# A change to a kernel

A Trainium2 kernel in raw Bass. Each change is traced through the code before it is run; then its result is given, and at the end why.

## The inputs

From the reference program:

~~~python
kernel_name = 'mk_adj_resnorm_d2_adj_r2_0b7c56'
~~~

The reference program's inputs, by name, type and shape:

~~~text
x: float32 [64, 128, 128]
adj: int32 [64, 128, 128]
nodemask: float32 [64, 128]
L0_gnn_W_fwd: float32 [128, 128]
L0_gnn_W_bwd: float32 [128, 128]
L0_gnn_W_loop: float32 [128, 128]
L0_gnn_Wg_fwd: float32 [128, 128]
L0_gnn_Wg_bwd: float32 [128, 128]
L0_gnn_Wg_loop: float32 [128, 128]
L0_gnn_b_fwd: float32 [39, 128]
L0_gnn_b_bwd: float32 [39, 128]
L0_gnn_b_loop: float32 [1, 128]
L0_gnn_bg_fwd: float32 [39, 128]
L0_gnn_bg_bwd: float32 [39, 128]
L0_gnn_bg_loop: float32 [1, 128]
L1_gnn_W: float32 [128, 128]
L1_gnn_a: float32 [256]
~~~

## The kernel

This version passes the check below. Parts that the changes do not touch are left out, as marked.

~~~python
import concourse.bass as bass
from concourse import mybir
from contextlib import ExitStack
F32 = mybir.dt.float32
BF16 = mybir.dt.bfloat16
I32 = mybir.dt.int32
ALU = mybir.AluOpType
ACT = mybir.ActivationFunctionType
X_AXIS = mybir.AxisListType.X
B, N, D = 64, 128, 128
G = 4
GROUPS = B // G
RING = 4
AGES = 5
RELATIONS = 39
EPS = 1e-5
SLOPE = 0.2
MASKED = -2.0 ** 126
FLOOR = -1e30
TINY = 1e-30
PARTS = 3
TERMS = PARTS * G * 2
class Group:
    def __init__(self, quad, offset, live=True):
        self.quad, self.offset, self.live = quad, offset, live
        self.slot = offset % RING
        self.half = offset % 2
        self.done = RING * quad + offset + 1
        self.loads = 16 * (quad + offset // RING + 1)
        self.stores = 16 * (2 * quad + offset // 2 + 2)
    def back(self, n):
        return Group(self.quad, self.offset - n)
def steps(engine, quad0, body):
    def step(quad, j, k):
        groups = []
        for age in range(AGES):
            live = k is None or 0 <= k - age < GROUPS
            groups.append(Group(quad, j - age, live))
        body(*groups)
    for k in range(RING):
        step(quad0, k, k)
    with engine.Fori(quad0 + 1, quad0 + GROUPS // RING) as quad:
        for j in range(RING):
            step(quad, j, None)
    for j in range(AGES - 1):
        step(quad0 + GROUPS // RING, j, GROUPS + j)
def wait_reuse(engine, semaphore, count):
    if not isinstance(count, int) or count > 0:
        engine.wait_ge(semaphore, count)
def gnn_kernel(nc, x_both, adj, w_loop, wT_loop, wgT_loop, b_loop, bg_loop, w_dir, wT_dir, wgT_dir, rel_bias,
               w_att, wT_att, a_att, identity, selectors, out):
    extra_dram = nc.dram_tensor("relation_messages", [N, B, D], F32, kind="Internal").ap()
    ctx = ExitStack()
    with ctx:
        def sb(name, shape, dt=F32):
            return ctx.enter_context(nc.sbuf_tensor(name, shape, dt))
        def sem(name):
            return ctx.enter_context(nc.semaphore(name))
        x_sb = sb("x_sb", [128, RING, 2, G, 128])
        adj_sb = sb("adj_sb", [N, RING, G, N], I32)
        extra_sb = sb("extra_sb", [N, RING, G, D])
        gate_sb = sb("gate_sb", [N, 2, G, D])
# ... lines 63 to 66 left out
        y_sb = sb("y_sb", [N, 2, G, D])
        stats1 = sb("stats1", [N, 2, G, 6])
        mv1 = sb("mv1", [N, 2, G, 2])
        norm1 = sb("norm1", [N, 2, 4, G])
        x1_sb = sb("x1_sb", [N, RING, G, D])
        x1T_sb = sb("x1T_sb", [D, 2, G, N])
        wh_sb = sb("wh_sb", [N, RING, G, D + 2])
        parts_sb = sb("parts_sb", [N, 2, PARTS, G, 2], BF16)
        rest_sb = sb("rest_sb", [N, 2, G, 2])
        rows_sb = sb("rows_sb", [TERMS, 2, N], BF16)
        slope_sb = sb("slope_sb", [N, 2, G, N])
        logit_sb = sb("logit_sb", [N, 2, G, N])
        rowmax = sb("rowmax", [N, 2, G])
        negmax = sb("negmax", [N, 2, G])
        e_sb = sb("e_sb", [N, 2, G, N])
        rowsum = sb("rowsum", [N, 2, G])
        safesum = sb("safesum", [N, 2, G])
        rinv = sb("rinv", [N, 2, G])
        eT_sb = sb("eT_sb", [N, 2, G, N])
        z_sb = sb("z_sb", [N, 2, G, D])
        stats2 = sb("stats2", [N, 2, G, 6])
        mv2 = sb("mv2", [N, 2, G, 2])
        norm2 = sb("norm2", [N, 2, 3, G])
# ... lines 90 to 95 left out
        ident = sb("ident", [128, 128])
# ... lines 97 to 105 left out
        neg_half = sb("neg_half", [N, G])
        eps_sb = sb("eps_sb", [N, G])
# ... lines 108 to 111 left out
        w1u = sb("w1u", [D, D + 2])
        a_sb = sb("a_sb", [D, 2])
# ... lines 114 to 133 left out
        def bank(name, free=(512,), dt=F32):
            return ctx.enter_context(nc.psum_tensor(name, [128, *free], dt))
        ps_t0 = bank("ps_t0", (G, 128))
        ps_t1 = bank("ps_t1", (G, 128))
        ps_hg = [bank(f"ps_hg{i}", (2, 256)) for i in range(2)]
# ... lines 139 to 141 left out
        ps_m = bank("ps_m", (G, 128))
        wh_ps = [t[:, 0:2 * (D + 2)].rearrange("p (b d) -> p b d", b=2) for t in (ps_w0, ps_w1)]
        rows_ps = ps_w0[0:TERMS, 384:448].bitcast(BF16)
# ... lines 145 to 148 left out
        s_stored = [sem(f"stored{i}") for i in range(2)]
        s_w0, s_w1 = sem("loop_weights_in"), sem("loop_biases_in")
        s_w2, s_w3 = sem("attention_weights_in"), sem("identity_in")
        names = ("hg_ready0 hg_ready1 gate_ready0 gate_ready1 vals_ready one_ready zero_ready over_ready total_ready "
                 "o_ready sum_ready y_ready stats1_ready mv1_ready negmean1_ready var1_ready rstd1_ready shift1_ready "
                 "x1_ready x1T_ready x1T_copied wh_ready0 wh_ready1 wh_copied hi_ready rest_ready mid_ready parts_ready "
                 "rows_ready rows_copied logit_ready slope_ready lrelu_ready rowmax_ready negmax_ready e_ready eT_ready "
                 "eT_copied m_ready safesum_ready rinv_ready z_ready stats2_ready mv2_ready negmean2_ready var2_ready "
                 "rstd2_ready out_ready")
        s = {name: sem(name) for name in names.split()}
        s_const = sem("constants_ready")
        s_setup_pe = sem("setup_products")
        s_setup_dve = sem("setup_copies")
# ... lines 162 to 165 left out
        REL_PE = RELATIONS + 5
        REL_DVE = 4 * RELATIONS + 4
        SETUP_COPIES = 10
        block = ctx.enter_context(nc.Block())
        @block.sync
        def _(sp):
            QUADS = GROUPS // RING
# ... lines 173 to 185 left out
            def store(g, first):
                at = RING * (g.quad - first) + g.offset
                sp.wait_ge(s["out_ready"], g.done)
                sp.dma_start(out[:, bass.ds(at * G, G), :], out_sb[:, g.half]).then_inc(s_stored[g.half], 16)
# ... lines 190 to 236 left out
        def _(pe):
            pe.wait_ge(s_w0, 48)
            nc.tensor.matmul(ps_o[:, 0, :], w_sb[:, :], wgT_sb[:, :], start=True, stop=True).then_inc(s_setup_pe, 1)
            pe.wait_ge(s_w2, 48)
            nc.tensor.matmul(ps_m[:, 0, 0:2], watt_sb[:, :], a_sb[:, :], start=True, stop=True)\
                .then_inc(s_setup_pe, 1)
            pe.wait_ge(s_const, 4)
            pe.wait_ge(s_setup_dve, SETUP_COPIES)
            pe.wait_ge(s_w3, 32)
            def h_g(a, p):
                nc.tensor.matmul(ps_hg[p][:, :, :], ones_bf[0:96, :], bias_bf[0:96, :, :], start=True, stop=False)
                for i in range(2):
                    last = nc.tensor.matmul(ps_hg[p][:, i, :], x_sb[:, a.slot, 1, 2 * p + i, :], whg[:, :],
                                            start=False, stop=(i == 1))
                last.then_inc(s[f"hg_ready{p}"], 1)
            def body(a, b, c, d, e):
                if b.live:
                    pe.wait_ge(s["one_ready"], b.done)
                    pe.wait_ge(s["vals_ready"], b.done)
                    wait_reuse(pe, s["y_ready"], c.done)
                    for i in range(G):
                        last = nc.tensor.matmul(ps_o[:, i, :], one_sb[:, b.half, i, :], vals_sb[:, b.half, i, :],
                                                start=True, stop=True)
                    last.then_inc(s["o_ready"], 1)
                if c.live:
                    pe.wait_ge(s["x1T_copied"], c.done)
                    wait_reuse(pe, s["rows_copied"], d.done)
                    for p in range(2):
                        if p == 1:
                            wait_reuse(pe, s["lrelu_ready"], d.done)
                        for i in range(2):
                            last = nc.tensor.matmul(wh_ps[p][:, i, :], x1T_sb[:, c.half, 2 * p + i, :], w1u[:, :],
                                                    start=True, stop=True)
                        last.then_inc(s[f"wh_ready{p}"], 1)
                if a.live:
                    pe.wait_ge(s_x[a.slot], a.loads)
                    wait_reuse(pe, s["vals_ready"], b.done)
                    h_g(a, 0)
                    h_g(a, 1)
                if c.live:
                    pe.wait_ge(s["parts_ready"], c.done)
                    pe.wait_ge(s["wh_copied"], c.done)
                    nc.tensor.transpose(rows_ps, parts_sb[:, c.half].rearrange("n p b t -> n (p b t)"),
                                        ident_bf[:, :]).then_inc(s["rows_ready"], 1)
                if d.live:
                    pe.wait_ge(s["e_ready"], d.done)
                    wait_reuse(pe, s["eT_copied"], e.done)
                    for i in range(G):
                        last = nc.tensor.transpose(ps_t1[:, i, :], e_sb[:, d.half, i, :], ident[:, :])
                    last.then_inc(s["eT_ready"], 1)
                if c.live:
                    pe.wait_ge(s["zero_ready"], c.done)
                    pe.wait_ge(s["rows_copied"], c.done)
                    nc.tensor.matmul(logit_ps, masked_ident[:, :], zero_sb[:, c.slot], start=True, stop=False)
                    nc.tensor.matmul(logit_ps, rows_sb[:, c.half, :], sel[:, 0], start=False, stop=False)
                    for i in range(G):
                        last = nc.tensor.matmul(logit_ps[:, i, :], sel[:, 1, i, :], rows_sb[:, c.half, :],
                                                start=False, stop=(i == G - 1))
                    last.then_inc(s["logit_ready"], 1)
                if d.live:
                    pe.wait_ge(s["eT_copied"], d.done)
                    wait_reuse(pe, s["z_ready"], e.done)
                    for i in range(G):
                        last = nc.tensor.matmul(ps_m[:, i, :], eT_sb[:, d.half, i, :], wh_sb[:, d.slot, i, 0:D],
                                                start=True, stop=True)
                    last.then_inc(s["m_ready"], 1)
                if b.live:
                    pe.wait_ge(s["x1_ready"], b.done)
                    wait_reuse(pe, s["x1T_copied"], c.done)
                    for i in range(G):
                        last = nc.tensor.transpose(ps_t0[:, i, :], x1_sb[:, b.slot, i, :], ident[:, :])
                    last.then_inc(s["x1T_ready"], 1)
            steps(pe, 0, body)
            pe.wait_ge(s_flag, 2)
            pe.wait_ge(s["x1T_copied"], GROUPS)
# ... lines 312 to 340 left out
        def _(act):
            act.dma_start(wgT_sb[:, :], wgT_loop).then_inc(s_w0, 16)
            act.dma_start(bias_in[:, 0:D], b_loop.broadcast_to([128, D])).then_inc(s_w1, 16)
            act.dma_start(bias_in[:, D:2 * D], bg_loop.broadcast_to([128, D])).then_inc(s_w1, 16)
            act.dma_start(watt_sb[:, :], w_att).then_inc(s_w2, 16)
            act.dma_start(w1u[:, 0:D], wT_att).then_inc(s_w2, 16)
            act.dma_start(a_sb[:, :], a_att).then_inc(s_w2, 16)
            act.dma_start(ident[:, :], identity).then_inc(s_w3, 16)
            act.dma_start(sel_f[:, :, :, :], selectors.rearrange("r (c b n) -> r c b n", c=2, b=G)).then_inc(s_w3, 16)
            act.wait_ge(s_const, 4)
            def body(a, b, c, d, e):
                if a.live:
                    act.wait_ge(s_adj[a.slot], a.loads)
                    wait_reuse(act, s["total_ready"], c.done)
                    nc.scalar.activation(adj_over[:, a.half], adj_sb[:, a.slot], ACT.Relu, bias=neg_one[:, :],
                                         accum_out=adj_sum[:, a.half:a.half + 1]).then_inc(s["over_ready"], 1)
                if c.live:
                    for p in range(2):
                        act.wait_ge(s[f"wh_ready{p}"], c.done)
                        last = nc.scalar.copy(wh_sb[:, c.slot, 2 * p:2 * p + 2, :], wh_ps[p])
                    last.then_inc(s["wh_copied"], 1)
                if d.live:
                    act.wait_ge(s["negmax_ready"], d.done)
                    for i in range(G):
                        last = nc.scalar.activation(e_sb[:, d.half, i, :], logit_sb[:, d.half, i, :], ACT.Exp,
                                                    bias=negmax[:, d.half, i:i + 1],
                                                    accum_out=rowsum[:, d.half, i:i + 1])
                    last.then_inc(s["e_ready"], 1)
                if a.live:
                    wait_reuse(act, s["vals_ready"], c.done)
                    for p in range(2):
                        act.wait_ge(s[f"hg_ready{p}"], a.done)
                        nc.scalar.activation(gate_sb[:, a.half, 2 * p:2 * p + 2, :], ps_hg[p][:, :, D:2 * D],
                                             ACT.Tanh, scale=0.5).then_inc(s[f"gate_ready{p}"], 1)
                if c.live:
                    act.wait_ge(s["rows_ready"], c.done)
                    wait_reuse(act, s["logit_ready"], e.done)
                    nc.scalar.copy(rows_sb[:, c.half, :], rows_ps).then_inc(s["rows_copied"], 1)
                if d.live:
                    act.wait_ge(s["eT_ready"], d.done)
                    nc.scalar.copy(eT_sb[:, d.half], ps_t1[:, :, :]).then_inc(s["eT_copied"], 1)
                if b.live:
                    act.wait_ge(s["shift1_ready"], b.done)
                    for i in range(G):
                        last = nc.scalar.activation(x1_sb[:, b.slot, i, :], y_sb[:, b.half, i, :], ACT.Identity,
                                                    bias=norm1[:, b.half, 3, i:i + 1],
                                                    scale=norm1[:, b.half, 2, i:i + 1])
                    last.then_inc(s["x1_ready"], 1)
                if c.live:
                    act.wait_ge(s["logit_ready"], c.done)
                    wait_reuse(act, s["lrelu_ready"], e.done)
                    nc.scalar.mul(slope_sb[:, c.half], logit_ps, SLOPE).then_inc(s["slope_ready"], 1)
                if b.live:
                    act.wait_ge(s["x1T_ready"], b.done)
                    wait_reuse(act, s["wh_ready1"], b.back(2).done)
                    nc.scalar.copy(x1T_sb[:, b.half], ps_t0[:, :, :]).then_inc(s["x1T_copied"], 1)
# ... lines 397 to 407 left out
        def _(dve):
# ... lines 409 to 436 left out
            nc.vector.tensor_copy(sel[:, :, :, :], sel_f[:, :, :, :]).then_inc(s_setup_dve, 1)
            dve.wait_ge(s_setup_pe, 2)
            nc.vector.tensor_copy(w1u[:, D:D + 2], ps_m[:, 0, 0:2]).then_inc(s_setup_dve, 1)
            def values(a, p):
                dve.wait_ge(s[f"gate_ready{p}"], a.done)
                return nc.vector.scalar_tensor_tensor(
                    vals_sb[:, a.half, 2 * p:2 * p + 2, :], gate_sb[:, a.half, 2 * p:2 * p + 2, :], 1.0,
                    ps_hg[p][:, :, 0:D], ALU.add, ALU.mult)
            def body(a, b, c, d, e, extra=False):
                if b.live:
                    dve.wait_ge(s["o_ready"], b.done)
                    wait_reuse(dve, s["x1_ready"], b.back(2).done)
                    messages = ps_o[:, :, :]
# ... lines 450 to 455 left out
                    nc.vector.scalar_tensor_tensor(y_sb[:, b.half], messages, 0.0, x_sb[:, b.slot, 0], ALU.max, ALU.add)\
                        .then_inc(s["y_ready"], 1)
                    dve.wait_ge(s["y_ready"], b.done)
                    for i in range(G):
                        last = nc.vector.bn_stats(stats1[:, b.half, i, :], y_sb[:, b.half, i, :])
                    last.then_inc(s["stats1_ready"], 1)
                if a.live:
                    dve.wait_ge(s_adj[a.slot], a.loads)
# ... lines 464 to 466 left out
                if b.live:
                    dve.wait_ge(s_const, 4)
                    dve.wait_ge(s["stats1_ready"], b.done)
                    for i in range(G):
                        last = nc.vector.bn_aggr(mv1[:, b.half, i, :], stats1[:, b.half, i, :])
                    last.then_inc(s["mv1_ready"], 1)
                if e.live:
                    dve.wait_ge(s["z_ready"], e.done)
                    for i in range(G):
                        last = nc.vector.bn_stats(stats2[:, e.half, i, :], z_sb[:, e.half, i, :])
                    last.then_inc(s["stats2_ready"], 1)
                if a.live:
                    values(a, 0)
                    wait_reuse(dve, s["logit_ready"], a.back(RING).done)
                    nc.vector.tensor_scalar(zero_sb[:, a.slot], adj_sb[:, a.slot], 0, None, ALU.is_equal)\
                        .then_inc(s["zero_ready"], 1)
                if e.live:
                    dve.wait_ge(s_const, 4)
                    dve.wait_ge(s["stats2_ready"], e.done)
                    for i in range(G):
                        last = nc.vector.bn_aggr(mv2[:, e.half, i, :], stats2[:, e.half, i, :])
                    last.then_inc(s["mv2_ready"], 1)
                if a.live:
                    values(a, 1).then_inc(s["vals_ready"], 1)
                if d.live:
                    dve.wait_ge(s["e_ready"], d.done)
                    nc.vector.tensor_scalar(safesum[:, d.half, :], rowsum[:, d.half, :], TINY, None, ALU.max)\
                        .then_inc(s["safesum_ready"], 1)
# ... lines 495 to 499 left out
                if d.live:
                    dve.wait_ge(s["safesum_ready"], d.done)
                    nc.vector.reciprocal(rinv[:, d.half, :], safesum[:, d.half, :]).then_inc(s["rinv_ready"], 1)
                if c.live:
# ... lines 504 to 506 left out
                if d.live:
                    dve.wait_ge(s["rinv_ready"], d.done)
                    dve.wait_ge(s["m_ready"], d.done)
                    if not c.live:
                        dve.wait_ge(s["out_ready"], d.back(2).done)
                    for i in range(G):
                        last = nc.vector.scalar_tensor_tensor(z_sb[:, d.half, i, :], ps_m[:, i, :],
                                                              rinv[:, d.half, i:i + 1], x1_sb[:, d.slot, i, :],
                                                              ALU.mult, ALU.add)
                        if i == 0 and c.live:
                            dve.wait_ge(s["rowmax_ready"], c.done)
                            nc.vector.tensor_scalar(negmax[:, c.half, :], rowmax[:, c.half, :], FLOOR, -1.0,
                                                    ALU.max, ALU.mult).then_inc(s["negmax_ready"], 1)
                    last.then_inc(s["z_ready"], 1)
                elif c.live:
# ... lines 522 to 524 left out
            steps(dve, 0, body)
# ... lines 526 to 562 left out
                def body_extra(a, b, c, d, e):
                    body(a, b, c, d, e, extra=True)
                steps(dve, GROUPS // RING, body_extra)
        @block.gpsimd
        def _(pool):
            nc.gpsimd.memset(neg_half[:, :], -0.5)
            nc.gpsimd.memset(zero_cols[:, :, :], 0.0)
            nc.gpsimd.memset(adj_total[:, :], 0.0)
            nc.gpsimd.memset(eps_sb[:, :], EPS).then_inc(s_const, 1)
            pool.wait_ge(s_const, 4)
            def scale(g, n, mv, norm):
                pool.wait_ge(s[f"mv{n}_ready"], g.done)
                nc.gpsimd.tensor_tensor(norm[:, g.half, 1, :], mv[:, g.half, :, 1], eps_sb[:, :], ALU.add)\
                    .then_inc(s[f"var{n}_ready"], 1)
                nc.gpsimd.tensor_scalar(norm[:, g.half, 0, :], mv[:, g.half, :, 0], -1.0, 1.0, ALU.mult, ALU.mult)\
                    .then_inc(s[f"negmean{n}_ready"], 1)
                pool.wait_ge(s[f"var{n}_ready"], g.done)
                nc.gpsimd.tensor_tensor(norm[:, g.half, 2, :], norm[:, g.half, 1, :], neg_half[:, :], ALU.pow)\
                    .then_inc(s[f"rstd{n}_ready"], 1)
            def body(a, b, c, d, e):
                if c.live:
                    e_cols = wh_sb[:, c.slot, :, D:D + 2]
                    pool.wait_ge(s["wh_copied"], c.done)
                    wait_reuse(pool, s["rows_ready"], e.done)
                    nc.gpsimd.tensor_tensor(parts_sb[:, c.half, 0], e_cols, zero_cols[:, :, :], ALU.add)\
                        .then_inc(s["hi_ready"], 1)
                    pool.wait_ge(s["hi_ready"], c.done)
                    nc.gpsimd.tensor_tensor(rest_sb[:, c.half], e_cols, parts_sb[:, c.half, 0], ALU.subtract)\
                        .then_inc(s["rest_ready"], 1)
                    pool.wait_ge(s["rest_ready"], c.done)
                    nc.gpsimd.tensor_tensor(parts_sb[:, c.half, 1], rest_sb[:, c.half], zero_cols[:, :, :], ALU.add)\
                        .then_inc(s["mid_ready"], 1)
                    pool.wait_ge(s["mid_ready"], c.done)
                    nc.gpsimd.tensor_tensor(parts_sb[:, c.half, 2], rest_sb[:, c.half], parts_sb[:, c.half, 1],
                                            ALU.subtract).then_inc(s["parts_ready"], 1)
                if b.live:
                    scale(b, 1, mv1, norm1)
                    pool.wait_ge(s["rstd1_ready"], b.done)
                    pool.wait_ge(s["negmean1_ready"], b.done)
                    nc.gpsimd.tensor_tensor(norm1[:, b.half, 3, :], norm1[:, b.half, 2, :], norm1[:, b.half, 0, :],
                                            ALU.mult).then_inc(s["shift1_ready"], 1)
                if a.live:
                    pool.wait_ge(s["over_ready"], a.done)
                    wait_reuse(pool, s["total_ready"], b.done)
                    nc.gpsimd.tensor_tensor(adj_total[:, :], adj_total[:, :], adj_sum[:, a.half:a.half + 1], ALU.add)\
                        .then_inc(s["total_ready"], 1)
                if e.live:
                    pool.wait_ge(s_stored[e.half], e.back(2).stores)
                    scale(e, 2, mv2, norm2)
                    pool.wait_ge(s_const, 4)
                    pool.wait_ge(s["rstd2_ready"], e.done)
                    pool.wait_ge(s["negmean2_ready"], e.done)
                    for i in range(G):
                        last = nc.gpsimd.tensor_scalar(out_sb[:, e.half, i, :], z_sb[:, e.half, i, :],
                                                       norm2[:, e.half, 0, i:i + 1], norm2[:, e.half, 2, i:i + 1],
                                                       ALU.add, ALU.mult)
                    last.then_inc(s["out_ready"], 1)
            steps(pool, 0, body)
            pool.wait_ge(s_flag, 4)
            some = pool.value_load(flag_sb[0:1, 0:1], min_val=0, max_val=N)
            with pool.If(some > 0):
                steps(pool, GROUPS // RING, body)
def kernel(x, adj, nodemask, L0_gnn_W_fwd, L0_gnn_W_bwd, L0_gnn_W_loop, L0_gnn_Wg_fwd, L0_gnn_Wg_bwd,
# ... lines 626 to 630 left out
    selectors = np.zeros((PARTS, G, 2, 2, G, N), np.float32)
    for b in range(G):
        for which in range(2):
# ... lines 634 to 636 left out
    def stacked(fwd, bwd):
        return np.stack([np.asarray(fwd), np.asarray(bwd)], axis=1)
    arrays = {
# ... lines 640 to 648 left out
        "identity": np.eye(128, dtype=np.float32),
# ... lines 650 to 653 left out
    ins = [nc.dram_tensor(name, a.shape, mybir.dt.from_np(a.dtype), kind="ExternalInput").ap()
           for name, a in arrays.items()]
    out = nc.dram_tensor("out", (N, B, D), F32, kind="ExternalOutput").ap()
# ... lines 657 to 660 left out
~~~

## The check

Each version is built for the chip and then run in the instruction-level simulator with its race detector on. The run must end, and the outputs must be finite and agree with the reference within bounds. A version can fail by a data race, a semaphore race, a deadlock, NaN or inf, wrong values, a read of memory that it has not written, or a refusal by the build. The simulator fills memory that was never written with NaN and refuses most reads of bytes that still belong to an earlier tile.

## Change 1, to the kernel above

~~~diff
--- before.py
+++ after.py
@@ -48,7 +48,7 @@
     if not isinstance(count, int) or count > 0:
         engine.wait_ge(semaphore, count)
 def gnn_kernel(nc, x_both, adj, w_loop, wT_loop, wgT_loop, b_loop, bg_loop, w_dir, wT_dir, wgT_dir, rel_bias,
-               w_att, wT_att, a_att, identity, selectors, out):
+               w_att, wT_att, a_att, centre, identity, selectors, out):
     extra_dram = nc.dram_tensor("relation_messages", [N, B, D], F32, kind="Internal").ap()
     ctx = ExitStack()
     with ctx:
@@ -64,12 +64,11 @@
         one_sb = sb("one_sb", [N, 2, G, N])
         zero_sb = sb("zero_sb", [N, RING, G, N], BF16)
         sum_sb = sb("sum_sb", [N, 2, G, D])
-        y_sb = sb("y_sb", [N, 2, G, D])
+        y_sb = sb("y_sb", [N, RING, G, D])
         stats1 = sb("stats1", [N, 2, G, 6])
         mv1 = sb("mv1", [N, 2, G, 2])
-        norm1 = sb("norm1", [N, 2, 4, G])
-        x1_sb = sb("x1_sb", [N, RING, G, D])
-        x1T_sb = sb("x1T_sb", [D, 2, G, N])
+        norm1 = sb("norm1", [N, RING, 2, G])
+        yT_sb = sb("yT_sb", [D, 2, G, N])
         wh_sb = sb("wh_sb", [N, RING, G, D + 2])
         parts_sb = sb("parts_sb", [N, 2, PARTS, G, 2], BF16)
         rest_sb = sb("rest_sb", [N, 2, G, 2])
@@ -81,12 +80,12 @@
         e_sb = sb("e_sb", [N, 2, G, N])
         rowsum = sb("rowsum", [N, 2, G])
         safesum = sb("safesum", [N, 2, G])
-        rinv = sb("rinv", [N, 2, G])
+        y_scale = sb("y_scale", [N, 2, G])
         eT_sb = sb("eT_sb", [N, 2, G, N])
         z_sb = sb("z_sb", [N, 2, G, D])
         stats2 = sb("stats2", [N, 2, G, 6])
         mv2 = sb("mv2", [N, 2, G, 2])
-        norm2 = sb("norm2", [N, 2, 3, G])
+        norm2 = sb("norm2", [N, 2, 5, G])
         out_sb = sb("out_sb", [N, 2, G, D])
         adj_over = sb("adj_over", [N, 2, G, N])
         adj_sum = sb("adj_sum", [N, 2])
@@ -109,7 +108,9 @@
         wgT_sb = sb("wgT_sb", [D, D])
         watt_sb = sb("watt_sb", [D, D])
         whg = sb("whg", [D, 2 * D])
+        w1u_raw = sb("w1u_raw", [D, D + 2])
         w1u = sb("w1u", [D, D + 2])
+        centre_sb = sb("centre_sb", [D, D])
         a_sb = sb("a_sb", [D, 2])
         wdir_sb = sb("wdir_sb", [D, 2, D])
         wgTdir_sb = sb("wgTdir_sb", [D, 2, D])
@@ -150,10 +151,10 @@
         s_w0, s_w1 = sem("loop_weights_in"), sem("loop_biases_in")
         s_w2, s_w3 = sem("attention_weights_in"), sem("identity_in")
         names = ("hg_ready0 hg_ready1 gate_ready0 gate_ready1 vals_ready one_ready zero_ready over_ready total_ready "
-                 "o_ready sum_ready y_ready stats1_ready mv1_ready negmean1_ready var1_ready rstd1_ready shift1_ready "
-                 "x1_ready x1T_ready x1T_copied wh_ready0 wh_ready1 wh_copied hi_ready rest_ready mid_ready parts_ready "
+                 "o_ready sum_ready y_ready stats1_ready mv1_ready var1_ready rstd1_ready "
+                 "yT_ready yT_copied wh_ready0 wh_ready1 wh_copied hi_ready rest_ready mid_ready parts_ready "
                  "rows_ready rows_copied logit_ready slope_ready lrelu_ready rowmax_ready negmax_ready e_ready eT_ready "
-                 "eT_copied m_ready safesum_ready rinv_ready z_ready stats2_ready mv2_ready negmean2_ready var2_ready "
+                 "eT_copied m_ready safesum_ready y_scale_ready square_ready eps_ready z_ready stats2_ready mv2_ready negmean2_ready var2_ready "
                  "rstd2_ready out_ready")
         s = {name: sem(name) for name in names.split()}
         s_const = sem("constants_ready")
@@ -165,7 +166,7 @@
         s_rel_pe, s_rel_dve, s_rel_act = sem("rel_products"), sem("rel_vector"), sem("rel_gates")
         REL_PE = RELATIONS + 5
         REL_DVE = 4 * RELATIONS + 4
-        SETUP_COPIES = 10
+        SETUP_COPIES = 11
         block = ctx.enter_context(nc.Block())
         @block.sync
         def _(sp):
@@ -237,9 +238,12 @@
         def _(pe):
             pe.wait_ge(s_w0, 48)
             nc.tensor.matmul(ps_o[:, 0, :], w_sb[:, :], wgT_sb[:, :], start=True, stop=True).then_inc(s_setup_pe, 1)
-            pe.wait_ge(s_w2, 48)
+            pe.wait_ge(s_w2, 64)
             nc.tensor.matmul(ps_m[:, 0, 0:2], watt_sb[:, :], a_sb[:, :], start=True, stop=True)\
                 .then_inc(s_setup_pe, 1)
+            pe.wait_ge(s_setup_dve, SETUP_COPIES - 1)
+            nc.tensor.matmul(ps_m[:, 1:3, :].rearrange("p a b -> p (a b)")[:, 0:D + 2], centre_sb[:, :], w1u_raw[:, :],
+                             start=True, stop=True).then_inc(s_setup_pe, 1)
             pe.wait_ge(s_const, 4)
             pe.wait_ge(s_setup_dve, SETUP_COPIES)
             pe.wait_ge(s_w3, 32)
@@ -258,32 +262,34 @@
                         last = nc.tensor.matmul(ps_o[:, i, :], one_sb[:, b.half, i, :], vals_sb[:, b.half, i, :],
                                                 start=True, stop=True)
                     last.then_inc(s["o_ready"], 1)
-                if c.live:
-                    pe.wait_ge(s["x1T_copied"], c.done)
-                    wait_reuse(pe, s["rows_copied"], d.done)
-                    for p in range(2):
-                        if p == 1:
-                            wait_reuse(pe, s["lrelu_ready"], d.done)
-                        for i in range(2):
-                            last = nc.tensor.matmul(wh_ps[p][:, i, :], x1T_sb[:, c.half, 2 * p + i, :], w1u[:, :],
-                                                    start=True, stop=True)
-                        last.then_inc(s[f"wh_ready{p}"], 1)
                 if a.live:
                     pe.wait_ge(s_x[a.slot], a.loads)
                     wait_reuse(pe, s["vals_ready"], b.done)
                     h_g(a, 0)
-                    h_g(a, 1)
+                if d.live:
+                    pe.wait_ge(s["e_ready"], d.done)
+                    wait_reuse(pe, s["eT_copied"], e.done)
+                    for i in range(G):
+                        last = nc.tensor.transpose(ps_t1[:, i, :], e_sb[:, d.half, i, :], ident[:, :])
+                    last.then_inc(s["eT_ready"], 1)
+                if b.live:
+                    pe.wait_ge(s["y_ready"], b.done)
+                    wait_reuse(pe, s["yT_copied"], c.done)
+                    for i in range(G):
+                        last = nc.tensor.transpose(ps_t0[:, i, :], y_sb[:, b.slot, i, :], ident[:, :])
+                    last.then_inc(s["yT_ready"], 1)
                 if c.live:
                     pe.wait_ge(s["parts_ready"], c.done)
                     pe.wait_ge(s["wh_copied"], c.done)
                     nc.tensor.transpose(rows_ps, parts_sb[:, c.half].rearrange("n p b t -> n (p b t)"),
                                         ident_bf[:, :]).then_inc(s["rows_ready"], 1)
                 if d.live:
-                    pe.wait_ge(s["e_ready"], d.done)
-                    wait_reuse(pe, s["eT_copied"], e.done)
-                    for i in range(G):
-                        last = nc.tensor.transpose(ps_t1[:, i, :], e_sb[:, d.half, i, :], ident[:, :])
-                    last.then_inc(s["eT_ready"], 1)
+                    pe.wait_ge(s["eT_copied"], d.done)
+                    wait_reuse(pe, s["z_ready"], e.done)
+                    for i in range(G):
+                        last = nc.tensor.matmul(ps_m[:, i, :], eT_sb[:, d.half, i, :], wh_sb[:, d.slot, i, 0:D],
+                                                start=True, stop=True)
+                    last.then_inc(s["m_ready"], 1)
                 if c.live:
                     pe.wait_ge(s["zero_ready"], c.done)
                     pe.wait_ge(s["rows_copied"], c.done)
@@ -293,22 +299,21 @@
                         last = nc.tensor.matmul(logit_ps[:, i, :], sel[:, 1, i, :], rows_sb[:, c.half, :],
                                                 start=False, stop=(i == G - 1))
                     last.then_inc(s["logit_ready"], 1)
-                if d.live:
-                    pe.wait_ge(s["eT_copied"], d.done)
-                    wait_reuse(pe, s["z_ready"], e.done)
-                    for i in range(G):
-                        last = nc.tensor.matmul(ps_m[:, i, :], eT_sb[:, d.half, i, :], wh_sb[:, d.slot, i, 0:D],
-                                                start=True, stop=True)
-                    last.then_inc(s["m_ready"], 1)
-                if b.live:
-                    pe.wait_ge(s["x1_ready"], b.done)
-                    wait_reuse(pe, s["x1T_copied"], c.done)
-                    for i in range(G):
-                        last = nc.tensor.transpose(ps_t0[:, i, :], x1_sb[:, b.slot, i, :], ident[:, :])
-                    last.then_inc(s["x1T_ready"], 1)
+                if a.live:
+                    h_g(a, 1)
+                if b.live:
+                    pe.wait_ge(s["yT_copied"], b.done)
+                    wait_reuse(pe, s["rows_copied"], c.done)
+                    for p in range(2):
+                        if p == 1:
+                            wait_reuse(pe, s["lrelu_ready"], c.done)
+                        for i in range(2):
+                            last = nc.tensor.matmul(wh_ps[p][:, i, :], yT_sb[:, b.half, 2 * p + i, :], w1u[:, :],
+                                                    start=True, stop=True)
+                        last.then_inc(s[f"wh_ready{p}"], 1)
             steps(pe, 0, body)
             pe.wait_ge(s_flag, 2)
-            pe.wait_ge(s["x1T_copied"], GROUPS)
+            pe.wait_ge(s["yT_copied"], GROUPS)
             nc.tensor.matmul(ps_t0[0:1, 0, 0:1], adj_high[:, :], ones_f[:, :], start=True, stop=True)\
                 .then_inc(s_flag, 1)
             pe.wait_ge(s_flag, 4)
@@ -343,57 +348,57 @@
             act.dma_start(bias_in[:, 0:D], b_loop.broadcast_to([128, D])).then_inc(s_w1, 16)
             act.dma_start(bias_in[:, D:2 * D], bg_loop.broadcast_to([128, D])).then_inc(s_w1, 16)
             act.dma_start(watt_sb[:, :], w_att).then_inc(s_w2, 16)
-            act.dma_start(w1u[:, 0:D], wT_att).then_inc(s_w2, 16)
+            act.dma_start(w1u_raw[:, 0:D], wT_att).then_inc(s_w2, 16)
             act.dma_start(a_sb[:, :], a_att).then_inc(s_w2, 16)
+            act.dma_start(centre_sb[:, :], centre).then_inc(s_w2, 16)
             act.dma_start(ident[:, :], identity).then_inc(s_w3, 16)
             act.dma_start(sel_f[:, :, :, :], selectors.rearrange("r (c b n) -> r c b n", c=2, b=G)).then_inc(s_w3, 16)
             act.wait_ge(s_const, 4)
+            def gates(a, p):
+                act.wait_ge(s[f"hg_ready{p}"], a.done)
+                nc.scalar.activation(gate_sb[:, a.half, 2 * p:2 * p + 2, :], ps_hg[p][:, :, D:2 * D],
+                                     ACT.Tanh, scale=0.5).then_inc(s[f"gate_ready{p}"], 1)
             def body(a, b, c, d, e):
+                if d.live:
+                    act.wait_ge(s["negmax_ready"], d.done)
+                    for i in range(G):
+                        last = nc.scalar.activation(e_sb[:, d.half, i, :], logit_sb[:, d.half, i, :], ACT.Exp,
+                                                    bias=negmax[:, d.half, i:i + 1],
+                                                    accum_out=rowsum[:, d.half, i:i + 1])
+                    last.then_inc(s["e_ready"], 1)
+                if a.live:
+                    wait_reuse(act, s["vals_ready"], c.done)
+                    gates(a, 0)
+                if d.live:
+                    act.wait_ge(s["eT_ready"], d.done)
+                    nc.scalar.copy(eT_sb[:, d.half], ps_t1[:, :, :]).then_inc(s["eT_copied"], 1)
+                if b.live:
+                    act.wait_ge(s["yT_ready"], b.done)
+                    wait_reuse(act, s["wh_ready1"], b.back(2).done)
+                    nc.scalar.copy(yT_sb[:, b.half], ps_t0[:, :, :]).then_inc(s["yT_copied"], 1)
+                if c.live:
+                    act.wait_ge(s["rows_ready"], c.done)
+                    wait_reuse(act, s["logit_ready"], e.done)
+                    nc.scalar.copy(rows_sb[:, c.half, :], rows_ps).then_inc(s["rows_copied"], 1)
                 if a.live:
                     act.wait_ge(s_adj[a.slot], a.loads)
                     wait_reuse(act, s["total_ready"], c.done)
                     nc.scalar.activation(adj_over[:, a.half], adj_sb[:, a.slot], ACT.Relu, bias=neg_one[:, :],
                                          accum_out=adj_sum[:, a.half:a.half + 1]).then_inc(s["over_ready"], 1)
                 if c.live:
-                    for p in range(2):
-                        act.wait_ge(s[f"wh_ready{p}"], c.done)
-                        last = nc.scalar.copy(wh_sb[:, c.slot, 2 * p:2 * p + 2, :], wh_ps[p])
-                    last.then_inc(s["wh_copied"], 1)
-                if d.live:
-                    act.wait_ge(s["negmax_ready"], d.done)
-                    for i in range(G):
-                        last = nc.scalar.activation(e_sb[:, d.half, i, :], logit_sb[:, d.half, i, :], ACT.Exp,
-                                                    bias=negmax[:, d.half, i:i + 1],
-                                                    accum_out=rowsum[:, d.half, i:i + 1])
-                    last.then_inc(s["e_ready"], 1)
-                if a.live:
-                    wait_reuse(act, s["vals_ready"], c.done)
-                    for p in range(2):
-                        act.wait_ge(s[f"hg_ready{p}"], a.done)
-                        nc.scalar.activation(gate_sb[:, a.half, 2 * p:2 * p + 2, :], ps_hg[p][:, :, D:2 * D],
-                                             ACT.Tanh, scale=0.5).then_inc(s[f"gate_ready{p}"], 1)
-                if c.live:
-                    act.wait_ge(s["rows_ready"], c.done)
-                    wait_reuse(act, s["logit_ready"], e.done)
-                    nc.scalar.copy(rows_sb[:, c.half, :], rows_ps).then_inc(s["rows_copied"], 1)
-                if d.live:
-                    act.wait_ge(s["eT_ready"], d.done)
-                    nc.scalar.copy(eT_sb[:, d.half], ps_t1[:, :, :]).then_inc(s["eT_copied"], 1)
-                if b.live:
-                    act.wait_ge(s["shift1_ready"], b.done)
-                    for i in range(G):
-                        last = nc.scalar.activation(x1_sb[:, b.slot, i, :], y_sb[:, b.half, i, :], ACT.Identity,
-                                                    bias=norm1[:, b.half, 3, i:i + 1],
-                                                    scale=norm1[:, b.half, 2, i:i + 1])
-                    last.then_inc(s["x1_ready"], 1)
-                if c.live:
                     act.wait_ge(s["logit_ready"], c.done)
                     wait_reuse(act, s["lrelu_ready"], e.done)
                     nc.scalar.mul(slope_sb[:, c.half], logit_ps, SLOPE).then_inc(s["slope_ready"], 1)
-                if b.live:
-                    act.wait_ge(s["x1T_ready"], b.done)
-                    wait_reuse(act, s["wh_ready1"], b.back(2).done)
-                    nc.scalar.copy(x1T_sb[:, b.half], ps_t0[:, :, :]).then_inc(s["x1T_copied"], 1)
+                if a.live:
+                    gates(a, 1)
+                if b.live:
+                    act.wait_ge(s["rstd1_ready"], b.done)
+                    for i in range(G):
+                        if i % 2 == 0:
+                            act.wait_ge(s[f"wh_ready{i // 2}"], b.done)
+                        last = nc.scalar.mul(wh_sb[:, b.slot, i, :], wh_ps[i // 2][:, i % 2, :],
+                                             norm1[:, b.slot, 1, i:i + 1])
+                    last.then_inc(s["wh_copied"], 1)
             steps(act, 0, body)
             act.wait_ge(s_flag, 4)
             some = act.value_load(flag_sb[0:1, 0:1], min_val=0, max_val=N)
@@ -436,7 +441,10 @@
             nc.vector.tensor_scalar(masked_ident[:, :], ident[:, :], MASKED, None, ALU.mult)
             nc.vector.tensor_copy(sel[:, :, :, :], sel_f[:, :, :, :]).then_inc(s_setup_dve, 1)
             dve.wait_ge(s_setup_pe, 2)
-            nc.vector.tensor_copy(w1u[:, D:D + 2], ps_m[:, 0, 0:2]).then_inc(s_setup_dve, 1)
+            nc.vector.tensor_copy(w1u_raw[:, D:D + 2], ps_m[:, 0, 0:2]).then_inc(s_setup_dve, 1)
+            dve.wait_ge(s_setup_pe, 3)
+            nc.vector.tensor_copy(w1u[:, :], ps_m[:, 1:3, :].rearrange("p a b -> p (a b)")[:, 0:D + 2])\
+                .then_inc(s_setup_dve, 1)
             def values(a, p):
                 dve.wait_ge(s[f"gate_ready{p}"], a.done)
                 return nc.vector.scalar_tensor_tensor(
@@ -445,7 +453,8 @@
             def body(a, b, c, d, e, extra=False):
                 if b.live:
                     dve.wait_ge(s["o_ready"], b.done)
-                    wait_reuse(dve, s["x1_ready"], b.back(2).done)
+                    if e.live:
+                        dve.wait_ge(s["stats2_ready"], e.done)
                     messages = ps_o[:, :, :]
                     if extra:
                         dve.wait_ge(s_extra[b.slot], b.loads - 16 * (GROUPS // RING))
@@ -453,11 +462,18 @@
                             .then_inc(s["sum_ready"], 1)
                         dve.wait_ge(s["sum_ready"], b.done - GROUPS)
                         messages = sum_sb[:, b.half]
-                    nc.vector.scalar_tensor_tensor(y_sb[:, b.half], messages, 0.0, x_sb[:, b.slot, 0], ALU.max, ALU.add)\
+                    nc.vector.scalar_tensor_tensor(y_sb[:, b.slot], messages, 0.0, x_sb[:, b.slot, 0], ALU.max, ALU.add)\
                         .then_inc(s["y_ready"], 1)
+                if e.live:
+                    dve.wait_ge(s_const, 4)
+                    dve.wait_ge(s["stats2_ready"], e.done)
+                    for i in range(G):
+                        last = nc.vector.bn_aggr(mv2[:, e.half, i, :], stats2[:, e.half, i, :])
+                    last.then_inc(s["mv2_ready"], 1)
+                if b.live:
                     dve.wait_ge(s["y_ready"], b.done)
                     for i in range(G):
-                        last = nc.vector.bn_stats(stats1[:, b.half, i, :], y_sb[:, b.half, i, :])
+                        last = nc.vector.bn_stats(stats1[:, b.half, i, :], y_sb[:, b.slot, i, :])
                     last.then_inc(s["stats1_ready"], 1)
                 if a.live:
                     dve.wait_ge(s_adj[a.slot], a.loads)
@@ -470,58 +486,50 @@
                     for i in range(G):
                         last = nc.vector.bn_aggr(mv1[:, b.half, i, :], stats1[:, b.half, i, :])
                     last.then_inc(s["mv1_ready"], 1)
-                if e.live:
-                    dve.wait_ge(s["z_ready"], e.done)
-                    for i in range(G):
-                        last = nc.vector.bn_stats(stats2[:, e.half, i, :], z_sb[:, e.half, i, :])
-                    last.then_inc(s["stats2_ready"], 1)
+                if d.live:
+                    dve.wait_ge(s["e_ready"], d.done)
+                    nc.vector.tensor_scalar(safesum[:, d.half, :], rowsum[:, d.half, :], 0.5, None, ALU.max)\
+                        .then_inc(s["safesum_ready"], 1)
                 if a.live:
                     values(a, 0)
+                if d.live:
+                    dve.wait_ge(s["safesum_ready"], d.done)
+                    dve.wait_ge(s["rstd1_ready"], d.done)
+                    nc.vector.tensor_tensor(y_scale[:, d.half, :], safesum[:, d.half, :], norm1[:, d.slot, 1, :], ALU.mult)\
+                        .then_inc(s["y_scale_ready"], 1)
+                if a.live:
                     wait_reuse(dve, s["logit_ready"], a.back(RING).done)
                     nc.vector.tensor_scalar(zero_sb[:, a.slot], adj_sb[:, a.slot], 0, None, ALU.is_equal)\
                         .then_inc(s["zero_ready"], 1)
-                if e.live:
-                    dve.wait_ge(s_const, 4)
-                    dve.wait_ge(s["stats2_ready"], e.done)
-                    for i in range(G):
-                        last = nc.vector.bn_aggr(mv2[:, e.half, i, :], stats2[:, e.half, i, :])
-                    last.then_inc(s["mv2_ready"], 1)
-                if a.live:
-                    values(a, 1).then_inc(s["vals_ready"], 1)
-                if d.live:
-                    dve.wait_ge(s["e_ready"], d.done)
-                    nc.vector.tensor_scalar(safesum[:, d.half, :], rowsum[:, d.half, :], TINY, None, ALU.max)\
-                        .then_inc(s["safesum_ready"], 1)
+                if d.live:
+                    dve.wait_ge(s["y_scale_ready"], d.done)
+                    dve.wait_ge(s["m_ready"], d.done)
+                    if not c.live:
+                        dve.wait_ge(s["out_ready"], d.back(2).done)
+                    for i in range(G):
+                        last = nc.vector.scalar_tensor_tensor(z_sb[:, d.half, i, :], y_sb[:, d.slot, i, :],
+                                                              y_scale[:, d.half, i:i + 1], ps_m[:, i, :],
+                                                              ALU.mult, ALU.add)
+                    last.then_inc(s["z_ready"], 1)
                 if c.live:
                     dve.wait_ge(s["slope_ready"], c.done)
                     wait_reuse(dve, s["e_ready"], e.done)
                     nc.vector.tensor_tensor(logit_sb[:, c.half], logit_ps, slope_sb[:, c.half], ALU.max)\
                         .then_inc(s["lrelu_ready"], 1)
-                if d.live:
-                    dve.wait_ge(s["safesum_ready"], d.done)
-                    nc.vector.reciprocal(rinv[:, d.half, :], safesum[:, d.half, :]).then_inc(s["rinv_ready"], 1)
-                if c.live:
                     dve.wait_ge(s["lrelu_ready"], c.done)
                     nc.vector.tensor_reduce(rowmax[:, c.half, :], logit_sb[:, c.half], X_AXIS, ALU.max)\
                         .then_inc(s["rowmax_ready"], 1)
-                if d.live:
-                    dve.wait_ge(s["rinv_ready"], d.done)
-                    dve.wait_ge(s["m_ready"], d.done)
-                    if not c.live:
-                        dve.wait_ge(s["out_ready"], d.back(2).done)
-                    for i in range(G):
-                        last = nc.vector.scalar_tensor_tensor(z_sb[:, d.half, i, :], ps_m[:, i, :],
-                                                              rinv[:, d.half, i:i + 1], x1_sb[:, d.slot, i, :],
-                                                              ALU.mult, ALU.add)
-                        if i == 0 and c.live:
-                            dve.wait_ge(s["rowmax_ready"], c.done)
-                            nc.vector.tensor_scalar(negmax[:, c.half, :], rowmax[:, c.half, :], FLOOR, -1.0,
-                                                    ALU.max, ALU.mult).then_inc(s["negmax_ready"], 1)
-                    last.then_inc(s["z_ready"], 1)
-                elif c.live:
+                if a.live:
+                    values(a, 1).then_inc(s["vals_ready"], 1)
+                if c.live:
                     dve.wait_ge(s["rowmax_ready"], c.done)
                     nc.vector.tensor_scalar(negmax[:, c.half, :], rowmax[:, c.half, :], FLOOR, -1.0,
                                             ALU.max, ALU.mult).then_inc(s["negmax_ready"], 1)
+                if d.live:
+                    dve.wait_ge(s["z_ready"], d.done)
+                    for i in range(G):
+                        last = nc.vector.bn_stats(stats2[:, d.half, i, :], z_sb[:, d.half, i, :])
+                    last.then_inc(s["stats2_ready"], 1)
             steps(dve, 0, body)
             dve.wait_ge(s["total_ready"], GROUPS)
             nc.vector.memset(ones_f[:, :], 1.0).then_inc(s_flag, 1)
@@ -570,15 +578,6 @@
             nc.gpsimd.memset(adj_total[:, :], 0.0)
             nc.gpsimd.memset(eps_sb[:, :], EPS).then_inc(s_const, 1)
             pool.wait_ge(s_const, 4)
-            def scale(g, n, mv, norm):
-                pool.wait_ge(s[f"mv{n}_ready"], g.done)
-                nc.gpsimd.tensor_tensor(norm[:, g.half, 1, :], mv[:, g.half, :, 1], eps_sb[:, :], ALU.add)\
-                    .then_inc(s[f"var{n}_ready"], 1)
-                nc.gpsimd.tensor_scalar(norm[:, g.half, 0, :], mv[:, g.half, :, 0], -1.0, 1.0, ALU.mult, ALU.mult)\
-                    .then_inc(s[f"negmean{n}_ready"], 1)
-                pool.wait_ge(s[f"var{n}_ready"], g.done)
-                nc.gpsimd.tensor_tensor(norm[:, g.half, 2, :], norm[:, g.half, 1, :], neg_half[:, :], ALU.pow)\
-                    .then_inc(s[f"rstd{n}_ready"], 1)
             def body(a, b, c, d, e):
                 if c.live:
                     e_cols = wh_sb[:, c.slot, :, D:D + 2]
@@ -595,26 +594,42 @@
                     pool.wait_ge(s["mid_ready"], c.done)
                     nc.gpsimd.tensor_tensor(parts_sb[:, c.half, 2], rest_sb[:, c.half], parts_sb[:, c.half, 1],
                                             ALU.subtract).then_inc(s["parts_ready"], 1)
-                if b.live:
-                    scale(b, 1, mv1, norm1)
-                    pool.wait_ge(s["rstd1_ready"], b.done)
-                    pool.wait_ge(s["negmean1_ready"], b.done)
-                    nc.gpsimd.tensor_tensor(norm1[:, b.half, 3, :], norm1[:, b.half, 2, :], norm1[:, b.half, 0, :],
-                                            ALU.mult).then_inc(s["shift1_ready"], 1)
+                if e.live:
+                    pool.wait_ge(s_stored[e.half], e.back(2).stores)
+                    pool.wait_ge(s["safesum_ready"], e.done)
+                    nc.gpsimd.tensor_tensor(norm2[:, e.half, 0, :], safesum[:, e.half, :], safesum[:, e.half, :], ALU.mult)\
+                        .then_inc(s["square_ready"], 1)
+                    pool.wait_ge(s["square_ready"], e.done)
+                    nc.gpsimd.tensor_tensor(norm2[:, e.half, 1, :], norm2[:, e.half, 0, :], eps_sb[:, :], ALU.mult)\
+                        .then_inc(s["eps_ready"], 1)
+                    pool.wait_ge(s["eps_ready"], e.done)
+                    pool.wait_ge(s["mv2_ready"], e.done)
+                    nc.gpsimd.tensor_tensor(norm2[:, e.half, 3, :], mv2[:, e.half, :, 1], norm2[:, e.half, 1, :], ALU.add)\
+                        .then_inc(s["var2_ready"], 1)
+                    nc.gpsimd.tensor_scalar(norm2[:, e.half, 2, :], mv2[:, e.half, :, 0], -1.0, 1.0, ALU.mult, ALU.mult)\
+                        .then_inc(s["negmean2_ready"], 1)
+                    pool.wait_ge(s["var2_ready"], e.done)
+                    nc.gpsimd.tensor_tensor(norm2[:, e.half, 4, :], norm2[:, e.half, 3, :], neg_half[:, :], ALU.pow)\
+                        .then_inc(s["rstd2_ready"], 1)
+                if b.live:
+                    pool.wait_ge(s["mv1_ready"], b.done)
+                    nc.gpsimd.tensor_tensor(norm1[:, b.slot, 0, :], mv1[:, b.half, :, 1], eps_sb[:, :], ALU.add)\
+                        .then_inc(s["var1_ready"], 1)
+                    pool.wait_ge(s["var1_ready"], b.done)
+                    nc.gpsimd.tensor_tensor(norm1[:, b.slot, 1, :], norm1[:, b.slot, 0, :], neg_half[:, :], ALU.pow)\
+                        .then_inc(s["rstd1_ready"], 1)
                 if a.live:
                     pool.wait_ge(s["over_ready"], a.done)
                     wait_reuse(pool, s["total_ready"], b.done)
                     nc.gpsimd.tensor_tensor(adj_total[:, :], adj_total[:, :], adj_sum[:, a.half:a.half + 1], ALU.add)\
                         .then_inc(s["total_ready"], 1)
                 if e.live:
-                    pool.wait_ge(s_stored[e.half], e.back(2).stores)
-                    scale(e, 2, mv2, norm2)
                     pool.wait_ge(s_const, 4)
                     pool.wait_ge(s["rstd2_ready"], e.done)
                     pool.wait_ge(s["negmean2_ready"], e.done)
                     for i in range(G):
                         last = nc.gpsimd.tensor_scalar(out_sb[:, e.half, i, :], z_sb[:, e.half, i, :],
-                                                       norm2[:, e.half, 0, i:i + 1], norm2[:, e.half, 2, i:i + 1],
+                                                       norm2[:, e.half, 2, i:i + 1], norm2[:, e.half, 4, i:i + 1],
                                                        ALU.add, ALU.mult)
                     last.then_inc(s["out_ready"], 1)
             steps(pool, 0, body)
@@ -646,6 +661,7 @@
         "rel_bias": np.concatenate([np.asarray(t) for t in (L0_gnn_b_fwd, L0_gnn_bg_fwd, L0_gnn_b_bwd,
                                                             L0_gnn_bg_bwd)], axis=1),
         "w_att": L1_gnn_W, "wT_att": np.asarray(L1_gnn_W).T, "a_att": np.asarray(L1_gnn_a).reshape(2, D).T,
+        "centre": np.eye(D, dtype=np.float32) - np.float32(1.0 / D),
         "identity": np.eye(128, dtype=np.float32),
         "selectors": selectors.reshape(TERMS, 2 * G * N),
     }
~~~

### Trace

1. The hunks, in order.
 - Signature and `arrays`: new input `centre`, [128,128].
 - Buffers: `y_sb` and `norm1` go to RING slots. `x1_sb` and `rinv` go. `yT_sb`, `y_scale`, `w1u_raw` and `centre_sb` arrive. `norm2` has 5 rows.
 - Semaphores: the x1, shift1, negmean1 and rinv names go; `yT_*`, `y_scale_ready`, `square_ready` and `eps_ready` arrive. `SETUP_COPIES` is 11.
 - PE: a third setup product into `ps_m`, and a new body order o(b), hg0(a), eT(d), yT(b), rows(c), m(d), logit(c), hg1(a), wh(b).
 - ACT: exp(d), gate0(a), eT copy(d), yT copy(b), rows copy(c), relu(a), slope(c), gate1(a), scaled wh copy(b).
 - DVE: y(b), aggr2(e), stats1(b), aggr1(b), safesum(d), values0(a), y_scale(d), zero(a), z(d), lrelu and rowmax(c), values1(a), negmax(c), stats2(d).
 - Pool: parts(c), square/eps/var2/rstd2(e), var1/rstd1(b), total(a), out(e). Pool now reads `safesum`.

2. Arithmetic. `centre` is I − 1/D and symmetric, so `w1u` = centre·w1u_raw and y·w1u equals (y − mean)·W. The ACT `mul` by `norm1[.., 1, ..]` supplies rstd. The new z is y·(sum·rstd) + m, which is the old z times the row sum plus a per-row constant. The second norm removes the constant, and eps times sum² matches the scale. An ordinary row has sum at least 1 because its maximum gives exp(0). A row with nothing unmasked has sum 0, m 0 and factor 0.5, and the norm still cancels it. The values agree.

3. Setup. Is `w1u_raw` complete before PE reads it? Columns 0:128 come by DMA under `pe.wait_ge(s_w2, 64)`, four loads of 16; columns 128:130 come from the DVE copy, which the wait for 10 covers if it is the tenth. The previous total was 10 with that copy last, so it is. The output covers fp32 columns 128 to 257 of one 512-column bank. PE's main body waits for 11, after the copy into `w1u`.

4. Can the new order deadlock? In a middle step, y(b) needs o(b), which needs the previous step's vals and one. yT(b) needs y(b). rows(c) needs parts(c), which needs the previous step's wh copy. m(d) needs the eT copy(d), early on ACT. logit(c) needs the rows copy(c), z(d) needs m(d), lrelu(c) needs slope(c), and wh(b) needs lrelu(c). The wh copy(b) needs wh(b) and rstd1(b). Pool's e block needs mv2(e), which DVE produces early from the previous step's stats2. No cycle appears.

5. The shared banks. `rows_ps` lies in `ps_w0`, beside `wh_ps[0]`. rows(c) waits for `wh_copied` c, and wh(b) waits for `rows_copied` c before p = 0 and `lrelu_ready` c before p = 1. The definition of `logit_ps` is left out; the `lrelu_ready` wait covers it if it is the other wh bank. `ps_m` is held by `z_ready` e, and `ps_t0` by `yT_copied` c.

6. `z_sb` half: z(d) overwrites what Pool's out of group d−2 read in the previous step. z now precedes lrelu(c), so does an order remain? With c live, `m_ready` d follows rows(c) on PE, which waited for `parts_ready` c, and Pool issues parts(c) after that out. The Trainium skill states that each Pool core finishes its share in order, and that MATMULs complete in program order. With c dead, `dve.wait_ge(s["out_ready"], d.back(2).done)` orders it.

7. `y_sb`, four slots: y(b) reuses the slot of b−4, whose z ran two steps earlier, and stats2 waited for that `z_ready`. Its transpose precedes m, which z waited for. `norm1` slots are behind `mv1_ready` b. For `mv1` halves, `o_ready` b follows PE's wait on `wh_copied` of group b−2, hence rstd1 of that group. That closes these reuses.

8. `safesum` has two halves and a new reader: `norm2[:, e.half, 0, :], safesum[:, e.half, :], safesum[:, e.half, :]` on Pool. What orders that read of group g before DVE's safesum(g+2)? Pool reads g when g is e; DVE overwrites one step later, when g+2 is d. In a middle step k = 10, d = 7 and Pool read group 5 in step 9. In step 9 Pool then did rstd1 of group 8, for which ACT's wh copy(8), the last ACT work of step 9, waited. ACT's exp(7) of step 10 follows that wait, and DVE's `dve.wait_ge(s["e_ready"], d.done)` follows exp(7). The order exists, but rests on b being live in the previous step.

9. Now the tail of the first pass, steps k = 16 to 19.
 - k = 17: d = 14, whose half held 12, read by Pool in step 16, where b = 15 was live. The chain of step 8 holds.
 - k = 18: d = 15, half 1, which held group 13. Pool reads 13 in step 17, where b = 16 is dead. Pool's step 17 is parts(15), square(13), eps(13), rstd2(13), out(13), with no rstd1.

10. Does another path reach DVE before safesum(15)? Before it in step 18, DVE's waits are `stats2_ready` for 14 (its own), `s_const`, and `e_ready` 15. exp(15) waits for `negmax_ready` 15, which DVE made in step 17. ACT's remaining step 17 work was exp(14), the eT copy(14), the rows copy(15) and slope(15). Its only Pool ancestor is `parts_ready` 15, signalled before square(13). DVE's own step 17 waits reach back through `m_ready` 14 to rows(15), again `parts_ready` 15. The a.live and b.live blocks, hidden lines among them, do not run in step 18. The wait `out_ready` for 13 stands in the z block, after safesum(15).

11. So Pool's square(13) read of half 1 and DVE's safesum(15) write of half 1 have no ordering. Pool's read also sits behind `pool.wait_ge(s_stored[e.half], e.back(2).stores)`, which a slow store of group 11 can hold up while DVE proceeds. If DVE wins, group 13 is scaled with the wrong eps. The old kernel read `safesum` on DVE alone, so no such wait was needed.

12. The other tail reuses. `mv2` for e = 15 at k = 19 overwrites that of 13, and the k = 18 z block waited for `out_ready` 13. For e = 14 at k = 18, parts(15) in step 17 follows Pool's read for 12 and reaches DVE through `m_ready` 14. Those are ordered; `norm2` belongs to Pool alone.

13. Weighing: arithmetic, setup and progress hold on the printed lines. The one fault is the unordered reuse of the `safesum` half at k = 18, present in every run of the first pass. A race detector that follows semaphores should report it, even though the usual timing probably gives right values. The forecast is a data race. The remaining doubt is whether the detector flags a pair well separated in time.

Verdict before the run: it fails with a data race (chance of passing: 14 in 100).

### Result

The version failed with a data race.

~~~text
RaceCondition: Single-core race (core 0)
WRITE(safesum) without proper synchronization with prior op READ(safesum) which is Pool instruction #242, but this WRITE is only synchronized with Pool instructions through #241.
Prior Instruction I-3355 :  PL TensorTensor wait:S[safesum_ready]>=14 out=[dt.float32@norm2_set+20:[[40, 128], [1, 4]]] in=[dt.float32@safesum_set+4:[[8, 128], [1, 4]], dt.float32@safesum_set+4:[[8, 128], [1, 4]]] op=AluOpType.mult  update:S[square_ready]++1
Current Instruction I-2506 : DVE TensorScalarPtr wait:S[e_ready]>=16 out=[dt.float32@safesum_set+4:[[8, 128], [1, 4]]] in=[dt.float32@rowsum_set+4:[[8, 128], [1, 4]], 0.5] op0=AluOpType.max reverse0=False op1=AluOpType.bypass reverse1=False apply_transpose=False is_tensor_scalar_addr=False is_scalar_tensor_tensor=False is_tensor_tensor_scan=False negate_second_output=False  update:S[safesum_ready]++1
~~~

## Trying a fix

Step 11 found this. Pool I-3355, `safesum_ready` >= 14, is square(13); DVE I-2506, `e_ready` >= 16, is safesum(15), both at `safesum_set+4`. The detector orders Pool only through #241, not read #242. The tail write needs `square_ready` for `d.back(2)`.

~~~diff
--- before.py
+++ after.py
@@ -489,4 +489,6 @@
                 if d.live:
                     dve.wait_ge(s["e_ready"], d.done)
+                    if not c.live:
+                        dve.wait_ge(s["square_ready"], d.back(2).done)
                     nc.vector.tensor_scalar(safesum[:, d.half, :], rowsum[:, d.half, :], 0.5, None, ALU.max)\
                         .then_inc(s["safesum_ready"], 1)
~~~

With d live and c dead, the count for group 13 is 14, raised when square(13) completes; the second pass continues the counts. Square(13) needs `parts_ready` work, an old store and safesum(13), nothing from DVE's step 18, so no cycle appears. Elsewhere b is live one step earlier and step 8's chain holds. The later increments come from Pool in order after the counted one. The remaining risk is a fault that this race hid, perhaps in left-out lines. Chance of passing: 88 in 100.

The patched version passed the check.

The run confirms that the added wait clears the reported race and leaves nothing else that the check reports; the patched version was not run on a chip. The patch cures the fault, since the wait counts the increment of the very read. It gives up one overlap: in step 18, and in the matching step of a second pass, DVE's `safesum` write waits for Pool's square, and so for an older store. The existing wait for `out_ready` of `d.back(2)`, moved up before the `safesum` write, would also order the pair, but it would wait for more of Pool's work.

## Why change 1 failed

The deciding rule comes from the code and the message: a tile's next write must be ordered after its last read on another engine, and no semaphore orders this pair. The Trainium skill, in "Trainium Architecture — The Big Picture", calls unsynchronised concurrent access to the same memory a real hazard. A chip could scale the group with a wrong eps if Pool is late, for instance behind `s_stored`; not run.

In the earlier kernel only DVE read `safesum`, in `reciprocal`, and waited for `rinv_ready`.

The trace in hindsight. Steps 8 to 11 decided it, and they hold. Step 3 inferred that the copy into `w1u_raw` is the tenth from the old total, with other setup lines left out; step 5 rested on the unseen definition of `logit_ps`. The detector did flag the pair that step 13 was unsure of; the message does not show how far apart in time the two ran. The trace named no second fault, and the patched version, which passed with a single added wait, agrees with that.

To carry over. When a buffer whose halves or slots are reused gains a reader on another engine, follow the order from that read to the next write of the same half or slot in the drain steps as well, where a dead stage may drop the semaphore that carried it in the steady loop.
